# Loading the edge endpoints as contiguous block rows and turning them into the per-partition layout on the TensorE during setup

A Trainium2 kernel in raw Bass, reviewed for correctness before it was run.

## The reference

~~~python
import numpy as np
import jax
import jax.numpy as jnp
def _softmax(x, axis=-1):
    return jax.nn.softmax(x, axis=axis)
def _gelu(x):
    return jax.nn.gelu(x, approximate=True)
def _silu(x):
    return jax.nn.silu(x)
def _sigmoid(x):
    return jax.nn.sigmoid(x)
def _layernorm(x, axis=-1, eps=1e-05):
    m = jnp.mean(x, axis=axis, keepdims=True)
    v = jnp.var(x, axis=axis, keepdims=True)
    return (x - m) / jnp.sqrt(v + eps)
def _scatter_add(tgt, idx, src, axis=0):
    return tgt.at[idx].add(src)
def _segment_sum(src, seg, n):
    return jax.ops.segment_sum(src, seg, n)
kernel_name = 'mk_gnn_preln_d2_gnn_r16_a24de4'
def setup_inputs(seed: int=0):
    np.random.seed(seed)
    _w = jnp.asarray
    def _rec_inputs():
        import jax
        import jax.numpy as jnp
        _gk = jax.random.key(seed)
        x = -0.0002117 + 1 * jax.random.normal(jax.random.fold_in(_gk, 1), (6250, 256), jnp.float32)
        src = jax.random.randint(jax.random.fold_in(_gk, 2), (100000,), 0, 6250, jnp.int32)
        dst = jax.random.randint(jax.random.fold_in(_gk, 3), (100000,), 0, 6250, jnp.int32)
        _o = jnp.argsort(dst, stable=True)
        src = src[_o]
        dst = dst[_o]
        return (x, src, dst)
    x, src, dst = _rec_inputs()
    def _L0_gnn_setup():
        import jax, jax.numpy as jnp
        import numpy as np
        N_NODES = 6250
        N_EDGES = 100000
        D = 256
        def _sage_layer(x, src, dst, inv_deg, W_self, W_neigh, b):
            agg = jax.ops.segment_sum(x[src], dst, num_segments=N_NODES)
            mean = agg * inv_deg[:, None]
            return x @ W_self + mean @ W_neigh + b
        key = jax.random.key(seed)
        ks = jax.random.split(key, 16)
        inp = {'features': jax.random.normal(ks[0], (N_NODES, D), dtype=jnp.float32), 'src': jax.random.randint(ks[1], (N_EDGES,), 0, N_NODES, dtype=jnp.int32), 'dst': jax.random.randint(ks[2], (N_EDGES,), 0, N_NODES, dtype=jnp.int32)}
        scale = 1.0 / np.sqrt(D)
        for i in range(3):
            inp[f'W{i}_self'] = jax.random.normal(ks[3 + 4 * i], (D, D), dtype=jnp.float32) * scale
            inp[f'W{i}_neigh'] = jax.random.normal(ks[4 + 4 * i], (D, D), dtype=jnp.float32) * scale
            inp[f'b{i}'] = jnp.zeros((D,), dtype=jnp.float32)
        return inp
    _L0_gnn_all = _L0_gnn_setup()
    _L0_gnn_in = {k: v for k, v in _L0_gnn_all.items() if k in ('W0_self', 'W0_neigh', 'b0', 'W1_self', 'W1_neigh', 'b1', 'W2_self', 'W2_neigh', 'b2')}
    del _L0_gnn_all
    def _L1_gnn_setup():
        import jax, jax.numpy as jnp
        import numpy as np
        N_NODES = 3125
        N_EDGES = 50000
        D_MODEL = 256
        NUM_HEADS = 8
        HEAD_DIM = D_MODEL // NUM_HEADS
        D_FF = 2 * D_MODEL
        NEG_SLOPE = 0.2
        BN_EPS = 1e-05
        def _batch_norm(h, g, b):
            mean = jnp.mean(h, axis=0)
            var = jnp.mean((h - mean) ** 2, axis=0)
            return (h - mean) * jax.lax.rsqrt(var + BN_EPS) * g + b
        key = jax.random.key(seed)
        ks = jax.random.split(key, 16)
        x = jax.random.normal(ks[0], (N_NODES, D_MODEL), dtype=jnp.float32)
        src = jax.random.randint(ks[1], (N_EDGES,), 0, N_NODES)
        off = jax.random.randint(ks[2], (N_EDGES,), 1, N_NODES)
        dst = (src + off) % N_NODES
        edge_index = jnp.stack([src, dst]).astype(jnp.int64)
        def lin(k, fi, fo):
            s = 1.0 / np.sqrt(fi)
            return jax.random.uniform(k, (fi, fo), jnp.float32, -s, s)
        inp = {'x': x, 'edge_index': edge_index, 'Wq': lin(ks[3], D_MODEL, D_MODEL), 'bq': jnp.zeros((D_MODEL,), jnp.float32), 'Wk': lin(ks[4], D_MODEL, D_MODEL), 'bk': jnp.zeros((D_MODEL,), jnp.float32), 'Wv': lin(ks[5], D_MODEL, D_MODEL), 'bv': jnp.zeros((D_MODEL,), jnp.float32), 'Wo': lin(ks[6], D_MODEL, D_MODEL), 'bo': jnp.zeros((D_MODEL,), jnp.float32), 'W1': lin(ks[7], D_MODEL, D_FF), 'b1': jnp.zeros((D_FF,), jnp.float32), 'W2': lin(ks[8], D_FF, D_MODEL), 'b2': jnp.zeros((D_MODEL,), jnp.float32), 'bn1_g': jnp.ones((D_MODEL,), jnp.float32), 'bn1_b': jnp.zeros((D_MODEL,), jnp.float32), 'bn2_g': jnp.ones((D_MODEL,), jnp.float32), 'bn2_b': jnp.zeros((D_MODEL,), jnp.float32)}
        return inp
    _L1_gnn_all = _L1_gnn_setup()
    _L1_gnn_in = {k: v for k, v in _L1_gnn_all.items() if k in ('Wq', 'bq', 'Wk', 'bk', 'Wv', 'bv', 'Wo', 'bo', 'W1', 'b1', 'W2', 'b2', 'bn1_g', 'bn1_b', 'bn2_g', 'bn2_b')}
    del _L1_gnn_all
    return {'x': x, 'src': src, 'dst': dst, 'L0_gnn_W0_self': _L0_gnn_in['W0_self'], 'L0_gnn_W0_neigh': _L0_gnn_in['W0_neigh'], 'L0_gnn_b0': _L0_gnn_in['b0'], 'L0_gnn_W1_self': _L0_gnn_in['W1_self'], 'L0_gnn_W1_neigh': _L0_gnn_in['W1_neigh'], 'L0_gnn_b1': _L0_gnn_in['b1'], 'L0_gnn_W2_self': _L0_gnn_in['W2_self'], 'L0_gnn_W2_neigh': _L0_gnn_in['W2_neigh'], 'L0_gnn_b2': _L0_gnn_in['b2'], 'L1_gnn_Wq': _L1_gnn_in['Wq'], 'L1_gnn_bq': _L1_gnn_in['bq'], 'L1_gnn_Wk': _L1_gnn_in['Wk'], 'L1_gnn_bk': _L1_gnn_in['bk'], 'L1_gnn_Wv': _L1_gnn_in['Wv'], 'L1_gnn_bv': _L1_gnn_in['bv'], 'L1_gnn_Wo': _L1_gnn_in['Wo'], 'L1_gnn_bo': _L1_gnn_in['bo'], 'L1_gnn_W1': _L1_gnn_in['W1'], 'L1_gnn_b1': _L1_gnn_in['b1'], 'L1_gnn_W2': _L1_gnn_in['W2'], 'L1_gnn_b2': _L1_gnn_in['b2'], 'L1_gnn_bn1_g': _L1_gnn_in['bn1_g'], 'L1_gnn_bn1_b': _L1_gnn_in['bn1_b'], 'L1_gnn_bn2_g': _L1_gnn_in['bn2_g'], 'L1_gnn_bn2_b': _L1_gnn_in['bn2_b']}
def reference(x, src, dst, L0_gnn_W0_self, L0_gnn_W0_neigh, L0_gnn_b0, L0_gnn_W1_self, L0_gnn_W1_neigh, L0_gnn_b1, L0_gnn_W2_self, L0_gnn_W2_neigh, L0_gnn_b2, L1_gnn_Wq, L1_gnn_bq, L1_gnn_Wk, L1_gnn_bk, L1_gnn_Wv, L1_gnn_bv, L1_gnn_Wo, L1_gnn_bo, L1_gnn_W1, L1_gnn_b1, L1_gnn_W2, L1_gnn_b2, L1_gnn_bn1_g, L1_gnn_bn1_b, L1_gnn_bn2_g, L1_gnn_bn2_b):
    import jax
    import jax.numpy as jnp
    def _L0_gnn_ref(features, src, dst, W0_self, W0_neigh, b0, W1_self, W1_neigh, b1, W2_self, W2_neigh, b2):
        import jax, jax.numpy as jnp
        import numpy as np
        N_NODES = 6250
        N_EDGES = 100000
        D = 256
        def _sage_layer(x, src, dst, inv_deg, W_self, W_neigh, b):
            agg = jax.ops.segment_sum(x[src], dst, num_segments=N_NODES)
            mean = agg * inv_deg[:, None]
            return x @ W_self + mean @ W_neigh + b
        deg = jax.ops.segment_sum(jnp.ones_like(src, dtype=features.dtype), dst, num_segments=N_NODES)
        inv_deg = 1.0 / jnp.maximum(deg, 1.0)
        h = _sage_layer(features, src, dst, inv_deg, W0_self, W0_neigh, b0)
        h = jax.nn.relu(h)
        h = _sage_layer(h, src, dst, inv_deg, W1_self, W1_neigh, b1)
        h = jax.nn.relu(h)
        h = _sage_layer(h, src, dst, inv_deg, W2_self, W2_neigh, b2)
        return h
    def _L1_gnn_ref(x, edge_index, Wq, bq, Wk, bk, Wv, bv, Wo, bo, W1, b1, W2, b2, bn1_g, bn1_b, bn2_g, bn2_b):
        import jax, jax.numpy as jnp
        import numpy as np
        N_NODES = 3125
        N_EDGES = 50000
        D_MODEL = 256
        NUM_HEADS = 8
        HEAD_DIM = D_MODEL // NUM_HEADS
        D_FF = 2 * D_MODEL
        NEG_SLOPE = 0.2
        BN_EPS = 1e-05
        def _batch_norm(h, g, b):
            mean = jnp.mean(h, axis=0)
            var = jnp.mean((h - mean) ** 2, axis=0)
            return (h - mean) * jax.lax.rsqrt(var + BN_EPS) * g + b
        N = x.shape[0]
        Qh = (x @ Wq + bq).reshape(N, NUM_HEADS, HEAD_DIM)
        Kh = (x @ Wk + bk).reshape(N, NUM_HEADS, HEAD_DIM)
        Vh = (x @ Wv + bv).reshape(N, NUM_HEADS, HEAD_DIM)
        s = jnp.einsum('nhc,nhc->nh', Qh, Kh) / jnp.sqrt(jnp.float32(HEAD_DIM))
        loops = jnp.arange(N, dtype=edge_index.dtype)
        src = jnp.concatenate([edge_index[0], loops])
        dst = jnp.concatenate([edge_index[1], loops])
        alpha = jax.nn.leaky_relu(s[src] + s[dst], NEG_SLOPE)
        m = jax.ops.segment_max(alpha, dst, num_segments=N)
        e = jnp.exp(alpha - m[dst])
        denom = jax.ops.segment_sum(e, dst, num_segments=N)
        a = e / denom[dst]
        msg = Vh[src] * a[:, :, None]
        attn = jax.ops.segment_sum(msg, dst, num_segments=N).reshape(N, D_MODEL)
        h = attn @ Wo + bo
        h = x + h
        h = _batch_norm(h, bn1_g, bn1_b)
        h2 = jax.nn.relu(h @ W1 + b1) @ W2 + b2
        h = _batch_norm(h + h2, bn2_g, bn2_b)
        return h
    edge_index = jnp.stack([src, dst])
    h = jnp.maximum(_layernorm(x, axis=-1), 0.0)
    x = x + _L0_gnn_ref(h, src, dst, L0_gnn_W0_self, L0_gnn_W0_neigh, L0_gnn_b0, L0_gnn_W1_self, L0_gnn_W1_neigh, L0_gnn_b1, L0_gnn_W2_self, L0_gnn_W2_neigh, L0_gnn_b2)
    h = jnp.maximum(_layernorm(x, axis=-1), 0.0)
    x = x + _L1_gnn_ref(h, edge_index, L1_gnn_Wq, L1_gnn_bq, L1_gnn_Wk, L1_gnn_bk, L1_gnn_Wv, L1_gnn_bv, L1_gnn_Wo, L1_gnn_bo, L1_gnn_W1, L1_gnn_b1, L1_gnn_W2, L1_gnn_b2, L1_gnn_bn1_g, L1_gnn_bn1_b, L1_gnn_bn2_g, L1_gnn_bn2_b)
    return x
_drawn_inputs = setup_inputs
def setup_inputs(seed=0):
    import zlib
    import numpy as np
    out = dict(_drawn_inputs(seed))
    spreads = {'L0_gnn_b0': (0.0, 0.1),
     'L0_gnn_b1': (0.0, 0.1),
     'L0_gnn_b2': (0.0, 0.1),
     'L1_gnn_bq': (0.0, 0.8),
     'L1_gnn_bk': (0.0, 0.8),
     'L1_gnn_bv': (0.0, 0.8),
     'L1_gnn_bo': (0.0, 0.8),
     'L1_gnn_b1': (0.0, 0.579),
     'L1_gnn_b2': (0.0, 0.8),
     'L1_gnn_bn1_g': (1.0, 0.2),
     'L1_gnn_bn1_b': (0.0, 0.8),
     'L1_gnn_bn2_g': (1.0, 0.2),
     'L1_gnn_bn2_b': (0.0, 0.1)}
    factors = {'L1_gnn_Wq': 8.0, 'L1_gnn_Wk': 8.0}
    for name, (base, spread) in spreads.items():
        noise = np.random.default_rng([zlib.crc32(name.encode()), seed]).standard_normal(out[name].shape)
        drawn = base * np.exp(spread * noise) if base else spread * noise
        out[name] = jnp.asarray(drawn.astype(out[name].dtype))
    for name, factor in factors.items():
        out[name] = (out[name] * factor).astype(out[name].dtype)
    return out
~~~

## The kernel before

This version passed the check below.

Parts that the change does not touch are left out, as marked.

~~~python
from contextlib import ExitStack
import concourse.bass as bass
from concourse import mybir
P = 128
ALU = mybir.AluOpType
ACT = mybir.ActivationFunctionType
AX = mybir.AxisListType
F32 = mybir.dt.float32
BF16 = mybir.dt.bfloat16
I32 = mybir.dt.int32
BIG = 1.0e30
EPS = 1e-5
SLOPE = 0.2
HEADS = 8
BJ = 4
BE = P * BJ
SLOTS = 7
AHEAD = 4
CHUNKS = 14
def gnn_kernel(nc, x, src, dst, sage_w, sage_b, Wq, bq, Wk, bk, Wv, bv, Wo, bo, W1, b1, W2, b2,
               bn1_g, bn1_b, bn2_g, bn2_b, out):
    N, D = x.shape
    E = src.shape[0]
    DF = W1.shape[1]
    C = D // HEADS
    KD, KF = D // P, DF // P
    NT = -(-N // P)
    NP = NT * P
    NL = N - (NT - 1) * P
    NB = -(-E // BE)
    EP = NB * BE
    VS = D + HEADS
    AUX = 2 * HEADS + 1
    CB = NB // CHUNKS
    CE = CB * BE
    CP = CHUNKS * HEADS
    COLS = NB * BJ
    BT = 4
    BN = BT * P
    BATCHES = NT // BT
    GO = 7
    ROUNDS = NB // SLOTS
    assert NB % SLOTS == 0 and NB % CHUNKS == 0 and KD == 2 and CP <= P
    assert NT % GO == 0 and BATCHES % 2 == 0 and NT - BATCHES * BT == 1
    def dram(name, shape, dt=F32):
        return nc.dram_tensor(name, shape, dt, kind="Internal").ap()
# ... lines 47 to 49 left out
    vs_table = dram("vs_table", (NP, VS))
    v_edges = dram("v_edges", (NB, P, BJ * D))
    dst_ext = dram("dst_ext", (1, EP + 2), I32)
    src_ext = dram("src_ext", (1, EP), I32)
    with ExitStack() as ctx:
        def sb(name, shape, dt=F32):
            return ctx.enter_context(nc.sbuf_tensor(name, shape, dt))
        def ps(name, shape):
            return ctx.enter_context(nc.psum_tensor(name, shape, F32))
        def sem(name):
            return ctx.enter_context(nc.semaphore(name))
        hN_words, ring_words = NT * D, SLOTS * BJ * VS
        T = CE + 2
        arena_words = 4 * T + T // 2 + 2 * COLS * HEADS
        arena = sb("arena", [P, arena_words])
        o_late = 2 * T
        h_nodes = arena[:, 0:hN_words].rearrange("p (t d) -> p t d", d=D)
# ... lines 67 to 72 left out
        x_rows_o = o_q + KD * 3 * D
        dst_b = arena[:, 0:SLOTS * BE].bitcast(I32).rearrange("p (s e) -> p s e", e=BE)
        alpha_t = arena[0:CP, 0:CE]
        fwd_t = arena[0:CP, T:T + CE]
        bwd_t = arena[0:CP, 2 * T:2 * T + CE]
        dst_t = arena[0:CP, 3 * T:4 * T].bitcast(I32)
        keep_t = arena[0:CP, 4 * T:4 * T + T // 2].bitcast(BF16)
        alpha_k = arena[:, T:T + COLS * HEADS].rearrange("p (k q) -> p k q", q=CP)
        max_e = arena[:, 3 * T:3 * T + COLS * HEADS].rearrange("p (k h) -> p k h", h=HEADS)
        o_se = 4 * T + T // 2
        s_src = arena[:, o_se:o_se + COLS * HEADS].rearrange("p (k h) -> p k h", h=HEADS)
        s_dst = arena[:, o_se + COLS * HEADS:o_se + 2 * COLS * HEADS].rearrange("p (k h) -> p k h", h=HEADS)
        aux_e = arena[:, 0:COLS * AUX].rearrange("p (k a) -> p k a", a=AUX)
        assert COLS * AUX <= 2 * T and x_rows_o + 7 * D <= o_se and ring_words <= 2 * COLS * HEADS
        h_cols = arena[:, o_late:o_late + hN_words].rearrange("p (t f n) -> p t f n", f=KD, n=P)
        v_ring = arena[:, o_se:o_se + SLOTS * BJ * (D + AUX)].rearrange("p (s w) -> p s w", w=D + AUX)
        o_f1 = o_late + hN_words
        f1 = arena[:, o_f1:o_f1 + 2 * KF * BN].rearrange("p (i m n) -> p i m n", i=2, m=KF)
        sums = arena[:, COLS * AUX:COLS * AUX + D + AUX]
        assert o_f1 + 2 * KF * BN <= o_se and COLS * AUX + D + AUX <= o_late
        o_late_w = o_se + SLOTS * BJ * (D + AUX)
        w_o = arena[:, o_late_w:o_late_w + KD * D].rearrange("p (k d) -> p k d", k=KD)
        w_1 = arena[:, o_late_w + KD * D:o_late_w + KD * (D + DF)].rearrange("p (k d) -> p k d", k=KD)
        w_2 = arena[:, o_late_w + KD * (D + DF):o_late_w + KD * (D + DF) + KF * D].rearrange("p (k d) -> p k d", k=KF)
        assert o_late_w + KD * (D + DF) + KF * D <= arena_words
        b_sage = sb("b_sage", [1, 3, D])
        b_qkv = arena[:, x_rows_o:x_rows_o + 3 * D]
        hln = arena[:, x_rows_o + 3 * D:x_rows_o + 4 * D]
        lhs_q = arena[:, x_rows_o + 4 * D:x_rows_o + 5 * D].rearrange("p (k n) -> p k n", n=P)
        cols = sb("cols", [P, 5 * KD + KF + KD])
        ident = sb("ident", [P, P])
        iota_n = sb("iota_n", [P, P])
        part = sb("part", [P, 1])
        tile_base = sb("tile_base", [P, NT])
        node_id = sb("node_id", [P, NT])
        iota_t = sb("iota_t", [P, P])
        zero_l = sb("zero_l", [P, P], BF16)
        zero_r = sb("zero_r", [P, D + AUX], BF16)
        ones_row = sb("ones_row", [1, P])
        src_e = sb("src_e", [P, COLS + SLOTS * BJ], I32)
        dst_i = sb("dst_i", [P, COLS], I32)
        dst_e = sb("dst_e", [P, COLS])
        idx = sb("idx", [P, 2, SLOTS * BJ], I32)
        onehot = sb("onehot", [P, BJ, P])
        s_node = sb("s_node", [P, NT, HEADS])
        tile_span = sb("tile_span", [1, NT], I32)
        need = sb("need", [1, NB + SLOTS], I32)
        NI = NB + SLOTS
        blocks_c = arena[:, o_se:o_se + NI]
        cmp_c = arena[:, o_se + NI:o_se + 2 * NI]
        starts_c, count_c, ones_c = (arena[:, o_se + 2 * NI + i:o_se + 2 * NI + i + 1] for i in range(3))
        need_f = arena[0:1, o_se + 3 * NI:o_se + 4 * NI]
        row_f = arena[0:1, o_se + 5 * NI + 3 * BE:o_se + 5 * NI + 3 * BE + NT + 1]
        pads = arena[0:1, o_se + 4 * NI:o_se + 4 * NI + 3 * BE].bitcast(I32).rearrange("a (i e) -> a i e", e=BE)
        tiles3 = sb("tiles3", [P, 3 * D])
        mean, h_self, x_tile = (tiles3[:, i * D:(i + 1) * D] for i in range(3))
        lhs = sb("lhs", [P, 2 * KD, P])
        qk = sb("qk", [P, 2 * D])
        vs_tile = sb("vs_tile", [P, VS])
        small = sb("small", [P, 64])
        bn6 = sb("bn6", [P, KD, NT, 6])
        bn2 = sb("bn2", [P, NT, 2])
        rstd = sb("rstd", [P, NT])
        shift = sb("shift", [P, NT])
        crow = tiles3[0:1, 0:6 * CP].rearrange("a (k q) -> a k q", k=6)
        ccol = sb("ccol", [P, 8])
        banks = ps("banks", [P, 8, 512])
        agg, dense, dense2, aux_ps = (banks[:, i, :] for i in (0, 2, 3, 4))
        tp, tp_q = (banks[:, i, :].rearrange("p (k n) -> p k n", n=P) for i in (1, 5))
        qk_ps = banks[:, 6, :]
        col_of, at = {}, 0
        for name, v, k in (("bo", bo, KD), ("g1", bn1_g, KD), ("b1n", bn1_b, KD), ("g2", bn2_g, KD),
                           ("b2n", bn2_b, KD), ("b2", b2, KD), ("b1", b1, KF)):
            col_of[name] = (at, k, v)
            at += k
        def col(name, k):
            return cols[:, col_of[name][0] + k:col_of[name][0] + k + 1]
        const_in = sem("const_in")
        ext_in = sem("ext_in")
        edges_in = sem("edges_in")
        pads_made = sem("pads_made")
        passed = sem("passed")
        consts_made = sem("consts_made")
        ident_made = sem("ident_made")
        walk_made = sem("walk_made")
        walk_turned = sem("walk_turned")
        block = ctx.enter_context(nc.Block())
        def wait(eng, semaphore, value):
# ... lines 161 to 171 left out
            for t in range(n, n + depth):
                step(t)
        def there(t):
            return not isinstance(t, int) or 0 <= t < NT
        def apart(eng):
            eng.sem_inc(passed, 1)
        setup_dmas = []
        for l in range(3):
            for m in range(2):
                setup_dmas.append((w_sage[:, l, m * KD:(m + 1) * KD, :], sage_w[l][m].rearrange("(k p) n -> p k n", p=P)))
            setup_dmas.append((b_sage[0:1, l, :], sage_b[l].rearrange("(a d) -> a d", a=1)))
        for i, (w, b) in enumerate(((Wq, bq), (Wk, bk), (Wv, bv))):
            setup_dmas.append((w_qkv[:, :, i * D:(i + 1) * D], w.rearrange("(k p) n -> p k n", p=P)))
            setup_dmas.append((b_qkv[:, i * D:(i + 1) * D], b.rearrange("(a d) -> a d", a=1).broadcast_to([P, D])))
        for name, (at, k, v) in col_of.items():
            for i in range(k):
                setup_dmas.append((cols[:, at + i:at + i + 1], v[i * P:(i + 1) * P].rearrange("(p a) -> p a", a=1)))
        CONSTS = 16 * len(setup_dmas)
        def setup_sync(sp):
            sp.dma_start(dst_ext[0:1, 1:1 + E].rearrange("a (r c) -> (a r) c", r=32),
                         dst.rearrange("(r c) -> r c", r=32)).then_inc(ext_in, 16)
            sp.dma_start(src_ext[0:1, 0:E].rearrange("a (r c) -> (a r) c", r=32),
                         src.rearrange("(r c) -> r c", r=32)).then_inc(ext_in, 16)
            sp.wait_ge(pads_made, 3)
            sp.dma_start(dst_ext[0:1, 0:1], pads[:, 1, 0:1]).then_inc(ext_in, 16)
            sp.dma_start(dst_ext[0:1, 1 + EP:2 + EP], pads[:, 1, 0:1]).then_inc(ext_in, 16)
            sp.dma_start(dst_ext[0:1, 1 + E:1 + EP], pads[:, 0, 0:EP - E]).then_inc(ext_in, 16)
            sp.dma_start(src_ext[0:1, E:EP], pads[:, 2, 0:EP - E]).then_inc(ext_in, 16)
            norm_x_sync(sp)
            sp.wait_ge(ext_in, 16 * 6)
            sp.dma_start(dst_i[:].rearrange("p (b j) -> p b j", j=BJ),
                         dst_ext[0:1, 1:1 + EP].rearrange("a (b p j) -> (a p) b j", p=P, j=BJ)).then_inc(edges_in, 16)
            sp.dma_start(src_e[:, 0:COLS].rearrange("p (b j) -> p b j", j=BJ),
                         src_ext[0:1, :].rearrange("a (b p j) -> (a p) b j", p=P, j=BJ)).then_inc(edges_in, 16)
        def setup_scalar(act):
            for to, of in setup_dmas:
                act.dma_start(to, of).then_inc(const_in, 16)
        def setup_gpsimd(pool):
            pool.memset(pads[:, 0, :], NP).then_inc(pads_made, 1)
            pool.memset(pads[:, 1, :], -1).then_inc(pads_made, 1)
            pool.memset(pads[:, 2, :], 0).then_inc(pads_made, 1)
            pool.iota(iota_n[:], [[1, P]], 0, 0, allow_small_or_imprecise_dtypes=True).then_inc(consts_made, 1)
            pool.iota(part[:], [[0, 1]], 0, 1, allow_small_or_imprecise_dtypes=True).then_inc(consts_made, 1)
            pool.iota(tile_base[:], [[P, NT]], 0, 0, allow_small_or_imprecise_dtypes=True).then_inc(consts_made, 1)
            pool.iota(node_id[:], [[P, NT]], 0, 1, allow_small_or_imprecise_dtypes=True).then_inc(consts_made, 1)
            pool.memset(zero_l[:], 0.0).then_inc(consts_made, 1)
            pool.memset(zero_r[:], 0.0).then_inc(consts_made, 1)
            pool.memset(src_e[:, COLS:], 0).then_inc(consts_made, 1)
            pool.memset(ones_row[:], 1.0).then_inc(consts_made, 1)
            pool.memset(ring[:, :, D:D + 1], 1.0).then_inc(consts_made, 1)
            pool.memset(ones_c, 1.0).then_inc(consts_made, 1)
            pool.iota(starts_c, [[0, 1]], 0, P, allow_small_or_imprecise_dtypes=True).then_inc(consts_made, 1)
            pool.iota(blocks_c, [[1, NI]], -SLOTS, 0, allow_small_or_imprecise_dtypes=True).then_inc(consts_made, 1)
        NCONST = 12
        def setup_vector(dve):
            dve.wait_ge(consts_made, NCONST)
            dve.tensor_scalar(ident[:], iota_n[:], part[:, 0:1], None, ALU.is_equal).then_inc(ident_made, 1)
        def walk_tables_vector(dve):
            TC = NT + 1
            dve.wait_ge(edges_in, 32)
            step = [0]
            def link(ins):
                step[0] += 1
                ins.then_inc(walk_made, 1)
                dve.wait_ge(walk_made, step[0])
            link(dve.tensor_copy(dst_e[:], dst_i[:]))
            dve.wait_ge(walk_turned, 1)
            link(dve.tensor_scalar(cmp_c[0:TC, 0:NB], banks[0:TC, 7, 0:NB], starts_c[0:TC], None, ALU.is_lt))
            link(dve.tensor_reduce(count_c[0:TC], cmp_c[0:TC, 0:NB], AX.X, ALU.add))
            link(dve.tensor_scalar(count_c[0:TC], count_c[0:TC], -1.0, 0.0, ALU.add, ALU.max))
            link(dve.tensor_scalar(cmp_c[0:NT], blocks_c[0:NT], count_c[0:NT], None, ALU.is_ge))
            dve.wait_ge(walk_turned, 2)
            link(dve.tensor_copy(row_f, banks[0:1, 6, 0:TC]))
            link(dve.scalar_tensor_tensor(tile_span[:], row_f[0:1, 1:TC], float(NB), row_f[0:1, 0:NT], ALU.mult, ALU.add))
            dve.wait_ge(walk_turned, 3)
            link(dve.tensor_tensor(need_f, banks[0:1, 5, 0:NI], blocks_c[0:1], ALU.add))
            link(dve.tensor_scalar(need_f, need_f, float(BJ), float(BJ), ALU.mult, ALU.add))
            assert step[0] == WALKED - 1
            dve.tensor_scalar(need[:], need_f, float(BJ), None, ALU.max).then_inc(walk_made, 1)
        WALKED = 10
        def walk_tables_tensor(pe):
            TC = NT + 1
            pe.wait_ge(consts_made, NCONST)
            pe.wait_ge(ident_made, 1)
            pe.wait_ge(walk_made, 1)
            pe.matmul(banks[0:TC, 7, 0:NB], ones_row[0:1, 0:TC], dst_e[0:1, 0:COLS:BJ], start=True, stop=True).then_inc(walk_turned, 1)
            pe.wait_ge(walk_made, 4)
            pe.matmul(banks[0:1, 6, 0:TC], count_c[0:TC], ident[0:TC, 0:TC], start=True, stop=True).then_inc(walk_turned, 1)
            pe.wait_ge(walk_made, 5)
            pe.matmul(banks[0:1, 5, 0:NI], ones_c[0:NT], cmp_c[0:NT], start=True, stop=True).then_inc(walk_turned, 1)
        ln_groups = [(t, min(t + 12, NT - 1)) for t in range(0, NT - 1, 12)]
        ln_groups[-1] = (ln_groups[-1][0], NT)
        ln_in = [sem(f"ln_in{g}") for g in range(len(ln_groups))]
        ln_stats = sem("ln_stats")
        ln_aggr = sem("ln_aggr")
        ln_var = sem("ln_var")
        ln_sqrt = sem("ln_sqrt")
        ln_fold = sem("ln_fold")
        ln_done = sem("ln_done")
        pad_zero = sem("pad_zero")
        stored0 = sem("stored0")
        x_tiles = x[0:(NT - 1) * P, :].rearrange("(t p) d -> p t d", p=P)
        def norm_x_sync(sp):
            for g, (t0, t1) in enumerate(ln_groups):
                t1 = min(t1, NT - 1)
                sp.dma_start(h_nodes[:, t0:t1, :], x_tiles[:, t0:t1, :]).then_inc(ln_in[g], 16)
            sp.wait_ge(pad_zero, 1)
            sp.dma_start(h_nodes[0:NL, NT - 1, :], x[(NT - 1) * P:N, :]).then_inc(ln_in[-1], 16)
        def norm_x_vector(dve):
            dve.memset(h_nodes[:, NT - 1, :], 0.0).then_inc(pad_zero, 1)
            def fold(g):
                t0, t1 = ln_groups[g]
                dve.wait_ge(ln_sqrt, g + 1)
                dve.reciprocal(rstd[:, t0:t1], rstd[:, t0:t1]).then_inc(ln_fold, 1)
                dve.wait_ge(ln_fold, 2 * g + 1)
                dve.scalar_tensor_tensor(shift[:, t0:t1], bn2[:, t0:t1, 0], -1.0, rstd[:, t0:t1],
                                         ALU.mult, ALU.mult).then_inc(ln_fold, 1)
            for g, (t0, t1) in enumerate(ln_groups):
                dve.wait_ge(ln_in[g], 32 if t1 == NT else 16)
# ... lines 291 to 315 left out
        PAIRS = NB + NT - 1
        TOTAL = dict(staged=ROUNDS + 1, slots_free=AHEAD + NB, rows_ready=NB, onehot_used=BJ * PAIRS,
                     onehot_made=BJ * PAIRS, base_moved=NT, agg_done=NT, deg=2 * NT, mean_made=NT, self_made=NT,
                     turned=NT, lhs_made=NT, out_done=NT, h_made=NT, stored=16 * NT, landed=16 * BJ * ROUNDS)
        W = {n: sem(n) for n in TOTAL if n != "landed"}
# ... lines 321 to 325 left out
        def gathers(pool, w, table, width, may_fill):
            IR = SLOTS * BJ
            def stage_indices(first, half):
                pool.tensor_copy(idx[:, half, :], src_e[:, bass.ds(first, IR)]).then_inc(W["staged"], 1)
            if w:
                pool.wait_ge(W["staged"], since("staged", w, 0))
# ... lines 332 to 345 left out
        def pairs_of(eng, i):
            return eng.value_load(need[0:1, bass.ds(i, 1)], min_val=0, max_val=BJ * (NB + NT + 1))
        def relay(sp, w):
            sp.sem_inc(W["slots_free"], AHEAD)
# ... lines 350 to 354 left out
                    sp.sem_inc(W["rows_ready"], 1)
        def span(eng, t):
            both = eng.value_load(tile_span[0:1, bass.ds(t, 1)], min_val=0, max_val=NB * NB - 1)
            return both % NB, both // NB
        def base_and_span(dve, w, t):
            b0, b1 = span(dve, t)
            if w > 0 or not isinstance(t, int) or t > 0:
                dve.wait_ge(W["onehot_made"], since("onehot_made", w, (b0 + t) * BJ))
            dve.tensor_scalar(iota_t[:], iota_n[:], tile_base[:, bass.ds(t, 1)], None, ALU.add).then_inc(W["base_moved"], 1)
            return b0, b1
        def onehots(dve, w, t, b0, b1, behind_first=None):
            dve.wait_ge(W["base_moved"], since("base_moved", min(w, 3), t + 1))
            apart(dve)
            def of_block(b):
                for j in range(BJ):
                    dve.wait_ge(W["onehot_used"], since("onehot_used", w, (b + t) * BJ + j + 1))
                    dve.tensor_scalar(onehot[:, j, :], iota_t[:], dst_e[:, bass.ds(b * BJ + j, 1)], None,
                                      ALU.is_equal).then_inc(W["onehot_made"], 1)
            if behind_first is None:
                with dve.Fori(b0, b1 + 1) as b:
                    of_block(b)
            else:
                of_block(b0)
                behind_first()
                with dve.If(b0 < b1):
                    with dve.Fori(b0 + 1, b1 + 1) as b:
                        of_block(b)
        def sage_gpsimd(pool, l):
            pool.wait_ge(*((stored0, 16 * len(ln_groups)) if l == 0 else (W["stored"], l * TOTAL["stored"])))
            pool.wait_ge(consts_made, NCONST)
            pool.wait_ge(edges_in, 32)
            def may_fill(i, s):
                pool.wait_ge(W["slots_free"], since("slots_free", l, i * SLOTS + s + 1))
            gathers(pool, l, tables[l], D, may_fill)
        def sage_sync(sp, l):
            relay(sp, l)
        def sage_tensor(pe, l):
            if l == 0:
                walk_tables_tensor(pe)
                pe.wait_ge(walk_made, WALKED)
                pe.wait_ge(const_in, CONSTS)
                pe.sem_inc(W["onehot_used"], BJ)
            def sums(t):
                b0, b1 = span(pe, t)
                wait(pe, W["mean_made"], since("mean_made", l, t))
                pe.matmul(agg[:, 0:D + 1], zero_l[:], zero_r[:, 0:D + 1], start=True, stop=False)
                with pe.Fori(b0, b1 + 1) as b:
                    pe.wait_ge(W["rows_ready"], since("rows_ready", l, b + 1))
                    for j in range(BJ):
                        pe.wait_ge(W["onehot_made"], since("onehot_made", l, (b + t) * BJ + j + 1))
                        pe.matmul(agg[:, 0:D + 1], onehot[:, j, :], ring[:, (b % SLOTS) * BJ + j, 0:D + 1],
                                  start=False, stop=False).then_inc(W["onehot_used"], 1)
                pe.matmul(agg[:, 0:D + 1], zero_l[:], zero_r[:, 0:D + 1], start=False, stop=True).then_inc(W["agg_done"], 1)
            def turn(t):
                wait(pe, W["lhs_made"], since("lhs_made", l, t))
                pe.wait_ge(W["self_made"], since("self_made", l, t + 1))
                for k in range(KD):
                    pe.transpose(tp[:, KD + k, :], h_self[:, k * P:(k + 1) * P], ident[:])
                pe.wait_ge(W["mean_made"], since("mean_made", l, t + 1))
                for k in range(KD):
                    last = pe.transpose(tp[:, k, :], mean[:, k * P:(k + 1) * P], ident[:])
                last.then_inc(W["turned"], 1)
            def products(t):
                wait(pe, W["h_made"], since("h_made", l, t))
                pe.matmul(dense[:, 0:D], ones_row[:], b_sage[0:1, l, :], start=True, stop=False)
                pe.wait_ge(W["lhs_made"], since("lhs_made", l, t + 1))
                for k in range(2 * KD):
                    last = pe.matmul(dense[:, 0:D], lhs[:, k, :], w_sage[:, l, k, :], start=False, stop=k == 2 * KD - 1)
                last.then_inc(W["out_done"], 1)
            def step(t):
                sums(t)
# ... lines 426 to 483 left out
        def sage_scalar(act, l):
            to = (tables[l + 1].rearrange("(t p) d -> t p d", p=P) if l < 2 else x1_dram)
            def own_rows(t):
                wait(act, W["turned"], since("turned", l, t))
# ... lines 488 to 492 left out
            def store(t):
                act.wait_ge(W["h_made"], since("h_made", l, t + 1))
                act.dma_start(to[t], h_nodes[:, t, :]).then_inc(W["stored"], 16)
            def step(t):
                own_rows(t)
# ... lines 498 to 502 left out
            def x_load(t):
                wait(act, W["h_made"], since("h_made", l, t))
                if isinstance(t, int) and t == NT - 1:
                    act.dma_start(x_tile[0:NL, :], x[(NT - 1) * P:N, :]).then_inc(x_in, 16)
                else:
# ... lines 508 to 532 left out
        Q = {n: sem(f"q_{n}") for n in ("var", "sqrt", "fold", "h_made", "turned", "lhs_made", "out_done",
# ... lines 534 to 553 left out
        def turn_normed_tensor(pe, t):
            pe.wait_ge(Q["h_made"], t + 1)
            wait(pe, Q["lhs_made"], t)
            for k in range(KD):
                last = pe.transpose(tp_q[:, k, :], hln[:, k * P:(k + 1) * P], ident[:])
            last.then_inc(Q["turned"], 1)
        def project_tensor(pe, t):
            pe.wait_ge(Q["lhs_made"], t + 1)
# ... lines 562 to 565 left out
            for k in range(KD):
                last = pe.matmul(dense2[:, 0:D], lhs_q[:, k, :], w_qkv[:, k, 2 * D:3 * D], start=k == 0, stop=k == KD - 1)
            last.then_inc(Q["out_done"], 1)
        def take_normed_scalar(act, t):
            act.wait_ge(Q["turned"], t + 1)
# ... lines 571 to 591 left out
        A = {n: sem(f"a_{n}") for n in ("s_taken", "zeroed", "sd_added",
# ... lines 593 to 595 left out
        VS_DONE = 16 * NT
# ... lines 597 to 604 left out
        def scan_marks_sync(sp):
# ... lines 606 to 609 left out
            for c in range(CHUNKS):
                sp.dma_start(dst_t[c * HEADS:(c + 1) * HEADS, 0:T],
                             dst_ext[0:1, c * CE:c * CE + T].broadcast_to([HEADS, T])).then_inc(dst_loaded, 16)
            sp.dma_start(dst_i[:].rearrange("p (b j) -> p b j", j=BJ),
                         dst_ext[0:1, 0:EP].rearrange("a (b p j) -> (a p) b j", p=P, j=BJ)).then_inc(dst_loaded, 16)
        def scan_marks_vector(dve):
            def link(step, ins):
# ... lines 617 to 625 left out
        def gather_values_sync(sp):
            def one_round(i):
                for s in range(SLOTS):
                    b = i * SLOTS + s
                    sp.wait_ge(W["onehot_used"], since("onehot_used", 3, pairs_of(sp, b)))
                    sp.dma_start(dst_b[:, s, :], dst_ext[0:1, bass.ds(b * BE + 1, BE)].broadcast_to([P, BE])).then_inc(sp_in[s], 16)
                    if s > 0 or not isinstance(i, int):
                        sp.wait_ge(sp_in[s - 1], (i + 1) * 16 if s > 0 else i * 16)
# ... lines 634 to 646 left out
        def gather_values_vector(dve):
# ... lines 648 to 650 left out
            with dve.Fori(0, NT) as t:
# ... lines 652 to 655 left out
                def one_hots(b, js):
                    for j in js:
                        dve.wait_ge(W["onehot_used"], since("onehot_used", 3, (b + t) * BJ + j + 1))
                        dve.tensor_scalar(onehot[:, j, :], dst_b[:, b % SLOTS, j:BE:BJ], small[:, 16:17], None,
                                          ALU.is_equal).then_inc(W["onehot_made"], 1)
                def add(b):
# ... lines 662 to 683 left out
        B = {n: sem(f"b_{n}") for n in ("step", "turned", "taken", "alpha", "scan", "row", "rowps",
                                        "colps", "max_made", "back", "back_taken", "args", "exps", "aux_made")}
        BG = CB
        def turn_bank(g):
            return banks[:, 5 + g % 2, :].rearrange("p (j n) -> p j n", n=P)
        def softmax_tensor(pe):
            pe.wait_ge(B["alpha"], 1)
            for g in range(BG):
                if g >= 2:
                    pe.wait_ge(B["taken"], g - 1)
                for j in range(BJ):
                    last = pe.transpose(turn_bank(g)[0:CP, j, :], alpha_k[:, g * BJ + j, :], ident[:])
                last.then_inc(B["turned"], 1)
            for d in range(2):
                pe.wait_ge(B["scan"], d + 1)
                for k in range(3):
                    last = pe.transpose(aux_ps[0:1, k * CP:(k + 1) * CP], ccol[0:CP, k:k + 1], ident[0:CP, 0:CP])
                last.then_inc(B["rowps"], 1)
                pe.wait_ge(B["row"], d + 1)
                pe.matmul(dense2[0:CP, 0:1], crow[0:1, 5, :], ones_row[0:1, 0:1], start=True, stop=True).then_inc(B["colps"], 1)
            for g in range(BG):
# ... lines 705 to 707 left out
                for j in range(BJ):
                    last = pe.transpose(turn_bank(g)[:, j, 0:CP], fwd_t[:, g * BE + j:(g + 1) * BE:BJ], ident[0:CP, 0:CP])
                last.then_inc(B["back"], 1)
        def softmax_scalar(act):
            for g in range(BG):
                act.wait_ge(B["turned"], g + 1)
                act.activation(alpha_t[:, g * BE:(g + 1) * BE].rearrange("q (p j) -> q p j", j=BJ),
                               turn_bank(g)[0:CP, :, :].rearrange("q j p -> q p j"), ACT.Copy).then_inc(B["taken"], 1)
            for g in range(BG):
                act.wait_ge(B["back"], g + 1)
                to = max_e.rearrange("p (c k) h -> p k c h", c=CHUNKS)[:, g * BJ:(g + 1) * BJ]
                act.activation(to, turn_bank(g)[:, :, 0:CP].rearrange("p j (c h) -> p j c h", h=HEADS), ACT.Copy).then_inc(B["back_taken"], 1)
            act.wait_ge(B["args"], 1)
            act.activation(aux_e[:, :, HEADS:2 * HEADS], s_dst[:], ACT.Exp).then_inc(B["exps"], 1)
            act.wait_ge(B["args"], 2)
            act.activation(aux_e[:, :, 0:HEADS], s_src[:], ACT.Exp).then_inc(B["exps"], 1)
        def softmax_vector(dve):
# ... lines 725 to 729 left out
            def loops(part):
                link(dve.tensor_tensor(s_dst[:, part], s_dst[:, part], s_dst[:, part], ALU.add))
                link(dve.scalar_tensor_tensor(s_dst[:, part], s_dst[:, part], SLOPE, s_dst[:, part], ALU.mult, ALU.max))
            dve.wait_ge(A["sd_added"], NB + NT)
            early = slice(0, (NB - CB) * BJ)
            dve.wait_ge(A["s_taken"], SLOTS + NB - CB)
            link(dve.tensor_tensor(s_src[:, early], s_src[:, early], s_dst[:, early], ALU.add))
            link(dve.scalar_tensor_tensor(s_src[:, early], s_src[:, early], SLOPE, s_src[:, early], ALU.mult, ALU.max))
            loops(early)
            late = slice((NB - CB) * BJ, COLS)
            dve.wait_ge(A["s_taken"], SLOTS + NB)
            for s in range(SLOTS):
                dve.wait_ge(a_stored[s], 16 * ROUNDS)
# ... lines 743 to 748 left out
            for d in range(2):
# ... lines 750 to 763 left out
                link(dve.memset(crow[0:1, 4, :], -BIG))
                to, of = (slice(1, CP), slice(0, CP - 1)) if d == 0 else (slice(0, CP - 1), slice(1, CP))
                link(dve.tensor_tensor(crow[0:1, 4, to], crow[0:1, 3, of], crow[0:1, 2, to], ALU.add))
                dve.tensor_copy(crow[0:1, 5, :].rearrange("a (c h) -> a h c", h=HEADS),
                                crow[0:1, 4, :].rearrange("a (h c) -> a h c", h=HEADS)).then_inc(B["row"], 1)
# ... lines 769 to 773 left out
            for g in range(BG):
                of = slice(g * BE, (g + 1) * BE)
                dve.tensor_tensor(fwd_t[:, of], fwd_t[:, of], bwd_t[:, of], ALU.max).then_inc(B["max_made"], 1)
            dve.wait_ge(B["back_taken"], BG)
            link(dve.tensor_tensor(max_e[:], max_e[:], s_dst[:], ALU.max))
            dve.tensor_tensor(s_dst[:], s_dst[:], max_e[:], ALU.subtract).then_inc(B["args"], 1)
            dve.tensor_tensor(s_src[:], s_src[:], max_e[:], ALU.subtract).then_inc(B["args"], 1)
            link(dve.tensor_tensor(aux_e[:, :, 2 * HEADS], dst_i[:], dst_e[:], ALU.is_lt))
            dve.wait_ge(B["exps"], 1)
            own = aux_e[:, :, HEADS:2 * HEADS]
            dve.tensor_tensor(own, own, aux_e[:, :, 2 * HEADS:AUX].broadcast_to([P, COLS, HEADS]),
                              ALU.mult).then_inc(B["aux_made"], 1)
        C2 = {n: sem(f"c_{n}") for n in ("aux_there", "rows_ready", "agg_done", "agg_taken", "step", "attn_made", "v_in", "hln_in",
                                         "turned", "lhs_made", "out_done", "h_made", "stats")}
        late_in = sem("late_in")
        def weigh_sync(sp):
            sp.wait_ge(B["exps"], 2)
            def one_round(i):
# ... lines 792 to 796 left out
                if isinstance(i, int):
                    for to, of in ((w_o, Wo), (w_1, W1), (w_2, W2)):
                        sp.dma_start(to, of.rearrange("(k p) n -> p k n", p=P)).then_inc(late_in, 16)
            first_and_rest(sp, ROUNDS, one_round)
        def weigh_gpsimd(pool):
# ... lines 802 to 812 left out
        def weigh_tensor(pe):
            AW = D + AUX
            def step(t):
# ... lines 816 to 828 left out
                if there(t - 1):
                    pe.wait_ge(C2["attn_made"], t)
                    wait(pe, C2["lhs_made"], t - 1)
                    for k in range(KD):
                        last = pe.transpose(tp[:, k, :], mean[:, k * P:(k + 1) * P], ident[:])
                    last.then_inc(C2["turned"], 1)
                if isinstance(t, int) and t == 1:
                    pe.wait_ge(late_in, 48)
                if there(t - 2):
# ... lines 838 to 840 left out
                    for f in range(KD):
# ... lines 842 to 844 left out
                        last = pe.matmul(dense[:, fs], h_self[:, fs], ident[:], start=False, stop=True)
                    last.then_inc(C2["out_done"], 1)
            pipeline(pe, NT, 2, step)
        def weigh_vector(dve):
            own, den = small[:, 8:16], small[:, 16:24]
            step = C2["step"]
            STEPS = 5
# ... lines 852 to 906 left out
        F = {n: sem(f"f_{n}") for n in ("step", "var", "root", "hb_made", "f1_done", "f1_taken", "z_done", "z_made",
                                        "stats2", "x1_in", "zs_made", "turned", "o_made", "o_out")}
        scale, bias, var = (lambda f, i=i: small[:, 32 + 8 * f + i:33 + 8 * f + i] for i in (3, 4, 2))
        FOLD_STEPS = 5 * KD
# ... lines 911 to 972 left out
        def feed_forward_tensor(pe):
            def first(i, half):
                for m in range(KF):
                    wait(pe, F["f1_taken"], KF * (i - 1) + m + 1)
                    for k in range(KD):
                        if m == 0:
                            pe.wait_ge(F["hb_made"], i * KD + k + 1)
                        last = pe.matmul(banks[:, m, 0:nodes_of(i)], w_1[:, k, m * P:(m + 1) * P], batch(i, k),
                                         start=k == 0, stop=k == KD - 1)
                    last.then_inc(F["f1_done"], 1)
            def second(i, half):
                for f in range(KD):
                    wait(pe, F["z_made"], KD * (i - 1) + f + 1)
                    for m in range(KF):
                        if f == 0:
                            pe.wait_ge(F["f1_taken"], i * KF + m + 1)
                        last = pe.matmul(banks[:, 4 + f, 0:nodes_of(i)], w_2[:, m, f * P:(f + 1) * P],
                                         f1[:, half, m, 0:nodes_of(i)], start=m == 0, stop=m == KF - 1)
                    last.then_inc(F["z_done"], 1)
            def two(i2):
                for half in range(2):
# ... lines 994 to 1001 left out
            for g in range(NT // GO):
# ... lines 1003 to 1007 left out
                for t in range(GO):
                    for f in range(KD):
                        at = t * D + f * P
                        last = pe.transpose(turned_bank(g)[:, at:at + P], h_cols[:, g * GO + t, f, :], ident[:])
                last.then_inc(F["turned"], 1)
        def feed_forward_scalar(act):
            roots(act, 0)
# ... lines 1015 to 1028 left out
            for g in range(NT // GO):
                for f in range(KD):
                    of = h_cols[:, g * GO:(g + 1) * GO, f, :]
                    act.activation(of, of, ACT.Identity, bias=bias(f), scale=scale(f)).then_inc(F["zs_made"], 1)
        def feed_forward_sync(sp):
            sp.wait_ge(C2["rows_ready"], NB)
            sp.wait_ge(C2["aux_there"], NB)
            for g in range(NT // GO):
                gs = slice(g * GO, (g + 1) * GO)
# ... lines 1038 to 1046 left out
        def _(sp):
            setup_sync(sp)
            sp.wait_ge(walk_made, WALKED)
            for l in range(3):
                sage_sync(sp, l)
# ... lines 1052 to 1092 left out
_INS = ["x", "src", "dst"] + [f"L0_gnn_{n}" for i in range(3) for n in (f"W{i}_self", f"W{i}_neigh", f"b{i}")] + [
    f"L1_gnn_{n}" for n in ("Wq", "bq", "Wk", "bk", "Wv", "bv", "Wo", "bo", "W1", "b1", "W2", "b2",
                            "bn1_g", "bn1_b", "bn2_g", "bn2_b")]
def kernel(**inputs):
# ... lines 1097 to 1102 left out
    for name in _INS:
        v = _np.ascontiguousarray(inputs[name])
        arrays[f"in_{name}_dram"] = v
        a[name] = nc.dram_tensor(f"in_{name}_dram", v.shape, _mybir.dt.from_np(v.dtype), kind="ExternalInput").ap()
    out = nc.dram_tensor("out_0_dram", inputs["x"].shape, _mybir.dt.float32, kind="ExternalOutput").ap()
# ... lines 1108 to 1114 left out
~~~

## The change

The setup used to load `dst_i` and `src_e` with DMAs whose contiguous runs were only four int32 long, which costs one tiny descriptor per partition and block. The new version loads both edge lists as rows of one whole block (512 edges, 2 KiB) into scratch in the arena and converts them to fp32. It transposes them on the TensorE into PSUM banks 0 to 3, and the VectorE copies them out into `dst_e` and `src_e` in the old layout. The walk-table semaphore counts are shifted by the added steps, and the gather engine now waits for the turned indices instead of the DMAs.

~~~diff
--- before.py
+++ after.py
@@ -122,8 +122,13 @@
         cmp_c = arena[:, o_se + NI:o_se + 2 * NI]
         starts_c, count_c, ones_c = (arena[:, o_se + 2 * NI + i:o_se + 2 * NI + i + 1] for i in range(3))
         need_f = arena[0:1, o_se + 3 * NI:o_se + 4 * NI]
         row_f = arena[0:1, o_se + 5 * NI + 3 * BE:o_se + 5 * NI + 3 * BE + NT + 1]
+        HB = NB // 2
+        o_raw = o_se + 6 * NI + 3 * BE
+        raw_i = arena[0:HB, o_raw:o_raw + 4 * BE].bitcast(I32).rearrange("p (k h e) -> p k h e", k=2, h=2)
+        raw_f = arena[0:HB, o_raw + 4 * BE:o_raw + 8 * BE].rearrange("p (k h e) -> p k h e", k=2, h=2)
+        assert NB % 2 == 0 and HB <= P and HB * BJ <= 512 and o_raw + 8 * BE <= arena_words
         pads = arena[0:1, o_se + 4 * NI:o_se + 4 * NI + 3 * BE].bitcast(I32).rearrange("a (i e) -> a i e", e=BE)
         tiles3 = sb("tiles3", [P, 3 * D])
         mean, h_self, x_tile = (tiles3[:, i * D:(i + 1) * D] for i in range(3))
         lhs = sb("lhs", [P, 2 * KD, P])
@@ -198,12 +203,12 @@
             sp.dma_start(dst_ext[0:1, 1 + E:1 + EP], pads[:, 0, 0:EP - E]).then_inc(ext_in, 16)
             sp.dma_start(src_ext[0:1, E:EP], pads[:, 2, 0:EP - E]).then_inc(ext_in, 16)
             norm_x_sync(sp)
             sp.wait_ge(ext_in, 16 * 6)
-            sp.dma_start(dst_i[:].rearrange("p (b j) -> p b j", j=BJ),
-                         dst_ext[0:1, 1:1 + EP].rearrange("a (b p j) -> (a p) b j", p=P, j=BJ)).then_inc(edges_in, 16)
-            sp.dma_start(src_e[:, 0:COLS].rearrange("p (b j) -> p b j", j=BJ),
-                         src_ext[0:1, :].rearrange("a (b p j) -> (a p) b j", p=P, j=BJ)).then_inc(edges_in, 16)
+            for k, of in ((0, dst_ext[0:1, 1:1 + EP]), (1, src_ext[0:1, :])):
+                for h in range(2):
+                    sp.dma_start(raw_i[:, k, h, :],
+                                 of[:, h * HB * BE:(h + 1) * HB * BE].rearrange("a (b e) -> (a b) e", e=BE)).then_inc(edges_in, 16)
         def setup_scalar(act):
             for to, of in setup_dmas:
                 act.dma_start(to, of).then_inc(const_in, 16)
         def setup_gpsimd(pool):
@@ -227,38 +232,51 @@
             dve.wait_ge(consts_made, NCONST)
             dve.tensor_scalar(ident[:], iota_n[:], part[:, 0:1], None, ALU.is_equal).then_inc(ident_made, 1)
         def walk_tables_vector(dve):
             TC = NT + 1
-            dve.wait_ge(edges_in, 32)
+            dve.wait_ge(edges_in, 64)
             step = [0]
             def link(ins):
                 step[0] += 1
                 ins.then_inc(walk_made, 1)
                 dve.wait_ge(walk_made, step[0])
-            link(dve.tensor_copy(dst_e[:], dst_i[:]))
-            dve.wait_ge(walk_turned, 1)
+            link(dve.tensor_copy(raw_f, raw_i))
+            for k, to in ((0, dst_e[:]), (1, src_e[:, 0:COLS])):
+                dve.wait_ge(walk_turned, k + 1)
+                for h in range(2):
+                    link(dve.tensor_copy(to[:, h * HB * BJ:(h + 1) * HB * BJ].rearrange("p (b j) -> p j b", j=BJ),
+                                         banks[:, 2 * k + h, 0:HB * BJ].rearrange("p (j b) -> p j b", j=BJ)))
+            assert step[0] == EDGES_TURNED
+            dve.wait_ge(walk_turned, 3)
             link(dve.tensor_scalar(cmp_c[0:TC, 0:NB], banks[0:TC, 7, 0:NB], starts_c[0:TC], None, ALU.is_lt))
             link(dve.tensor_reduce(count_c[0:TC], cmp_c[0:TC, 0:NB], AX.X, ALU.add))
             link(dve.tensor_scalar(count_c[0:TC], count_c[0:TC], -1.0, 0.0, ALU.add, ALU.max))
             link(dve.tensor_scalar(cmp_c[0:NT], blocks_c[0:NT], count_c[0:NT], None, ALU.is_ge))
-            dve.wait_ge(walk_turned, 2)
+            dve.wait_ge(walk_turned, 4)
             link(dve.tensor_copy(row_f, banks[0:1, 6, 0:TC]))
             link(dve.scalar_tensor_tensor(tile_span[:], row_f[0:1, 1:TC], float(NB), row_f[0:1, 0:NT], ALU.mult, ALU.add))
-            dve.wait_ge(walk_turned, 3)
+            dve.wait_ge(walk_turned, 5)
             link(dve.tensor_tensor(need_f, banks[0:1, 5, 0:NI], blocks_c[0:1], ALU.add))
             link(dve.tensor_scalar(need_f, need_f, float(BJ), float(BJ), ALU.mult, ALU.add))
             assert step[0] == WALKED - 1
             dve.tensor_scalar(need[:], need_f, float(BJ), None, ALU.max).then_inc(walk_made, 1)
-        WALKED = 10
+        EDGES_TURNED = 5
+        WALKED = EDGES_TURNED + 9
         def walk_tables_tensor(pe):
             TC = NT + 1
             pe.wait_ge(consts_made, NCONST)
             pe.wait_ge(ident_made, 1)
             pe.wait_ge(walk_made, 1)
+            for k in range(2):
+                for h in range(2):
+                    for j in range(BJ):
+                        last = pe.transpose(banks[:, 2 * k + h, j * HB:(j + 1) * HB], raw_f[:, k, h, j:BE:BJ], ident[0:HB, 0:HB])
+                last.then_inc(walk_turned, 1)
+            pe.wait_ge(walk_made, EDGES_TURNED)
             pe.matmul(banks[0:TC, 7, 0:NB], ones_row[0:1, 0:TC], dst_e[0:1, 0:COLS:BJ], start=True, stop=True).then_inc(walk_turned, 1)
-            pe.wait_ge(walk_made, 4)
+            pe.wait_ge(walk_made, EDGES_TURNED + 3)
             pe.matmul(banks[0:1, 6, 0:TC], count_c[0:TC], ident[0:TC, 0:TC], start=True, stop=True).then_inc(walk_turned, 1)
-            pe.wait_ge(walk_made, 5)
+            pe.wait_ge(walk_made, EDGES_TURNED + 4)
             pe.matmul(banks[0:1, 5, 0:NI], ones_c[0:NT], cmp_c[0:NT], start=True, stop=True).then_inc(walk_turned, 1)
         ln_groups = [(t, min(t + 12, NT - 1)) for t in range(0, NT - 1, 12)]
         ln_groups[-1] = (ln_groups[-1][0], NT)
         ln_in = [sem(f"ln_in{g}") for g in range(len(ln_groups))]
@@ -381,9 +399,9 @@
                         of_block(b)
         def sage_gpsimd(pool, l):
             pool.wait_ge(*((stored0, 16 * len(ln_groups)) if l == 0 else (W["stored"], l * TOTAL["stored"])))
             pool.wait_ge(consts_made, NCONST)
-            pool.wait_ge(edges_in, 32)
+            pool.wait_ge(walk_made, EDGES_TURNED)
             def may_fill(i, s):
                 pool.wait_ge(W["slots_free"], since("slots_free", l, i * SLOTS + s + 1))
             gathers(pool, l, tables[l], D, may_fill)
         def sage_sync(sp, l):
~~~

## The check

The check is the build for the chip, then a run in the instruction-level simulator with its race detector on. The run must end, and the outputs must be finite and agree with the reference within bounds. The ways it can end:

A. it passes
B. a data race: two accesses to the same memory (SBUF, PSUM or DRAM) that nothing orders, a PSUM bank conflict among them
C. a semaphore race: a wait that different increments can meet, or an increment or clear that is not ordered with a wait and can change what the wait sees
D. deadlock or hang: instructions wait on each other for ever, whether the build finds the cycle, the simulator stops, or the run times out
E. NaN or inf turns up in an output or on the way
F. wrong values: finite, but they differ from the reference by more than the check allows
G. a read of memory that was never written or still holds another tile's data, or an access out of bounds
H. the build refuses the kernel: no space, an operand or instruction that the hardware rules do not allow, or a check of the builder such as low-precision accumulation
I. the chip stops the program with an error

## The review, before the run

Sizes: NB=196, HB=98, BE=512, EP=100352, COLS=784, NT=49, NI=203, T=7170, o_se=32265, arena_words=o_se+12544.

**Arena placement.** Offsets from o_se:
- `blocks_c`, `cmp_c` and the three columns end at 409, and `need_f` covers 609–812.
- `pads` covers 812–2348, and `row_f` covers 2551–2601.
- `o_raw` is 2754, so `raw_i` covers 2754–4802 and `raw_f` covers 4802–6850, inside 12544.

None of these overlap. The scratch covers part of `s_src` and the first 578 words of `s_dst`. Those belong to the value-gather pass, whose semaphores sit far behind all users of the scratch.

The place of least trust is `ring`, because its definition is left out. At arena start + o_se its column of ones would hit `cmp_c`, so the old version would have had wrong degrees. At the arena's end it would overlap the new `raw_f`, and the ones from `pool.memset(ring[:, :, D:D + 1], 1.0)` would be lost. That placement would also have put the ring under `s_dst`, which is accumulated while the ring is live in the old, passing kernel. The ring therefore lies below o_se, where there is room after `h_nodes`. `w_sage` is also unseen, but it fits there too.

**Layout.** `raw_i[b', k, h, e]` holds edge (h·98+b')·512+e. The slice `raw_f[:, k, h, j:BE:BJ]` is [98,128], and its transpose puts edge (b, 4p+j) at partition p, column j·98+b'. The copy from `"p (j b) -> p j b"` to `"p (b j) -> p j b"` stores it at column b·4+j. That is the old layout. The halves cover 2·50176 = EP elements exactly, with the +1 offset kept for dst and pads included.

**Transpose legality.** It has 98 rows, 128 stationary columns at step 4, identity 98×98 and fp32 in and out. The existing `fwd_t[:, g * BE + j:(g + 1) * BE:BJ]` transposes have the same form with 112 rows. Four outputs take 392 of 512 words in a bank. Nothing accumulates, so repeated clearing of the written bits is harmless, as the Trainium skill's PSUM page says of packed transposes.

**Numerics.** Indices are at most 6272, exact in fp32, and the conversion back to int32 in `src_e` is exact.

**Semaphore counts.**
- `edges_in`: four DMAs × 16 = 64, waited only at the total.
- `walk_made`: the cast makes 1, the four copies 2–5 (`EDGES_TURNED`), and then is_lt 6, reduce 7, clamp 8, is_ge 9, row 10, span 11, need 12 and 13, final 14 (`WALKED`).
- PE waits 1, 5, 8 and 9, which match raw_f, dst_e, count_c and cmp_c.
- `walk_turned`: `last.then_inc` stands outside the h loop, so it counts 1 and 2 for the two lists, then 3, 4, 5 for the matmuls. DVE waits 1, 2, 3, 4, 5.
- Each semaphore has one compute producer, or is awaited only at its sum.

**PSUM order.** DVE reads banks 0 and 1 after `walk_turned` 1 while PE may write 2 and 3, which are different banks. PE reaches banks 0 to 3 again only after `pe.wait_ge(walk_made, WALKED)`.

**src_e and dst_i.** GpSimd reads `src_e` after `pool.wait_ge(walk_made, EDGES_TURNED)`, the last copy. Its own padding memset covers disjoint columns. `dst_i` loses its first load, but its visible late reader uses the copy that `scan_marks_sync` loads.

**Deadlock.** GpSimd now depends on PE and DVE. PE needs only constants, `ident` and the cast. DVE needs SP's DMAs, which wait on `pads_made`, `pad_zero` and `ext_in`. GpSimd supplies its share in `setup_gpsimd` before waiting, so there is no cycle.

**Uninitialised reads.** All 98 rows × 2048 words of `raw_i` are written by the four DMAs, and no reader goes past row 98.

Chances: A 86%, B 3%, C 1%, D 2%, E 1%, F 4%, G 1%, H 2%, I 0%.

Forecast: A

## The result

The version passed the check.

## Which parts matter

Each of these was run through the same check:

- the change without its part at lines 202 to 205 (from `sp.dma_start(dst_i[:].rearrange("p (b j) -> p b j", j=BJ),`) of the kernel before: deadlocked ("DeadlockException: Deadlock detected! / simulate(): machine quiescent with 43 timeline(s) still parked — deadlock: /   core 0 I-1260: parked on SemWait { wait: SyncWait { sync_type: semaphore, id: 131, ant_name: Some("turned"), wait_mode: sem_ge_imm, wait_value: Some(1), wait_reg: None }, receive_overhead_ns: 8 }")
- the change without its part at lines 231 to 238 (from `dve.wait_ge(edges_in, 32)`) of the kernel before: was refused by the build ("AssertionError:  /   line 1121, in kernel: gnn_kernel(nc, a["x"], a["src"], a["dst"], /   line 1078, in gnn_kernel: @block.vector")
- the change without its part at lines 257 to 385 (from `pe.matmul(banks[0:TC, 7, 0:NB], ones_row[0:1, 0:TC], dst_e[0:1, 0:COLS`) of the kernel before: read memory that it had not written, or went out of bounds ("RuntimeError: Attempt to read data for sbuf tensor dst_e (id: 20) accessed memory that's uninitialized")

## Why

The passing run shows that the new setup path is ordered and gives right indices in the simulator. The risky places, in the order in which the data moves, are these.

**DMA rows into `raw_i`.** Four DMAs (two lists, two halves) each add 16 to `edges_in`. The only visible wait is `dve.wait_ge(edges_in, 64)`, the full sum, so no partial count can release it.

The run with the two old DMAs put back supports this. They add 32, so the wait for 64 cannot be met, and that run deadlocked. In code order, `dve.wait_ge(edges_in, 64)` stands before the cast that makes `walk_made` 1. PE's `pe.wait_ge(walk_made, 1)` stands before `pe.wait_ge(walk_made, WALKED)`, which stands before the loop holding `last.then_inc(W["turned"], 1)`. The parked wait on `turned` >= 1 is therefore downstream of the missing 32. The printed line does not name the engine of that waiter.

**Cast, transposes and copies.** `link` counts the cast as 1 and the four copies as 2 to 5, which `EDGES_TURNED = 5` names. On PE, `last.then_inc(walk_turned, 1)` stands outside the `h` loop, so each list gives one increment after its eighth transpose. DVE waits with `dve.wait_ge(walk_turned, k + 1)`.

Had the increment stood inside the `h` loop, the first wait would have been met with bank 1 still unwritten or in progress (not run).

**`dst_e` into the walk matmul.** `dst_e` is now written only after the transposes. `pe.wait_ge(walk_made, EDGES_TURNED)` holds the matmul until all four copies are done. The run without the part at lines 257 to 385 has the old matmul directly behind `walk_made` 1, when only the cast has run. It stopped on `dst_e` "accessed memory that's uninitialized".

That part also holds the transposes themselves, the shifted PE waits and GpSimd's wait, so it does not test each of them alone. GpSimd keeping `edges_in` 32 by itself is not run.

**Step counts.** The later steps run from 6 to 13, and the last increment makes `WALKED` = 14. With lines 231 to 238 restored, the visible links number 9 while `WALKED - 1` is 13. This agrees with the AssertionError under `@block.vector`. The failing assert line itself is not printed, and the run says nothing about the data path.

**Layout.** The transpose of `raw_f[:, k, h, j:BE:BJ]` puts edge (b, 4p+j) on partition p at word j·98+b' of its bank. The copy pairs `"p (j b) -> p j b"` with `"p (b j) -> p j b"` and so restores column b·4+j. Dropping that reordering would permute blocks against j and give wrong sums (not run).

**PSUM.** Each bank takes 4·98 = 392 of its 512 words. DVE reads banks 0 and 1 while PE may write 2 and 3. PE returns to banks 0 to 3 only after `pe.wait_ge(walk_made, WALKED)`. The Trainium skill's PSUM page says that packed transposes in one bank are safe because nothing accumulates.

**Arena.** From `o_se`, `row_f` ends at 2601, and the scratch covers 2754 to 6850 of 12544. Where `ring` lies is not shown. The pass speaks against its ones columns sharing those bytes, since the four DMAs into `raw_i` or the cast into `raw_f` would have erased them.

The evidence gives no timing for either load.

## On a chip

The fp32 indices must come through the TensorE transposes and the conversion to int32 exactly. The simulator shows this, but nothing shown measures it for this kernel on a chip; the older code already sent `dst_e` values through an fp32 matmul. Whether the 2 KiB rows save time is also open: the skill's DMA page gives 512 B as the least transfer for line rate, but no run above was timed.

## The review in hindsight

The forecast was right. The deciding step was the count of both semaphores against the indentation: "`last.then_inc` stands outside the h loop, so it counts 1 and 2 for the two lists, then 3, 4, 5 for the matmuls", together with PE waits "1, 5, 8 and 9". Two of the left-out runs broke at waits of this kind: the missing half of `edges_in` deadlocked, and the old PE part, which also lacks the transposes, read `dst_e` before it was written. The review's "waited only at the total" and its matching of wait 5 with `dst_e` cover both.

The weakest step was "The ring therefore lies below o_se". It argued from the old kernel's pass to a placement that is not printed. It also did not weigh the visible `ring_words <= 2 * COLS * HEADS`, an assert that measures the ring against the size of the very region holding the new scratch. The result supports the harmlessness of the scratch. It does not show the ring's address, and the review was right to call this the place of least trust.

## What to carry to other kernels

When a direct load is replaced by load, convert and turn, follow each old consumer and check that its wait now names the last new step. Here a walk matmul left behind the first step, in a run that also lacked the transposes, read memory that had not been written.

When the number of DMAs on one semaphore changes, recount the sum against every wait on it. A wait for 64 against a total of 32 is a deadlock that can show up far downstream.

For transposes packed in one PSUM bank, check the bank's 512 words, and check that where one engine reads a bank that another engine writes, a wait orders the two; here the reads and writes that may overlap are in different banks.
